# A change to a kernel

A Trainium2 kernel in raw Bass. Each change is traced through the code before it is run; then its result is given, and at the end why.

## The inputs

From the reference program:

~~~python
kernel_name = 'mk_seq_postln_d2_jaxref_r4_8a5948'
~~~

The reference program's inputs, by name, type and shape:

~~~text
L0_attn_x: float32 [4, 1024, 256]
L0_attn_Wq: float32 [256, 256]
L0_attn_Wk: float32 [256, 256]
L0_attn_Wv: float32 [256, 512]
L0_attn_Wg: float32 [256, 512]
L0_attn_Wgk1: float32 [256, 16]
L0_attn_Wgk2: float32 [16, 256]
L0_attn_bgk2: float32 [256]
L0_attn_Wo: float32 [512, 256]
L0_attn_rms_w: float32 [128]
L0_ffn_ln_gamma: float32 [256]
L0_ffn_ln_beta: float32 [256]
L0_ffn_router_w: float32 [8, 256]
L0_ffn_gate_up_w: float32 [8, 1536, 256]
L0_ffn_down_w: float32 [8, 256, 768]
L0_ffn_shared_gate_up_w: float32 [512, 256]
L0_ffn_shared_down_w: float32 [256, 256]
L1_attn_Wq: float32 [512, 256]
L1_attn_bq: float32 [512]
L1_attn_Wk: float32 [512, 256]
L1_attn_bk: float32 [512]
L1_attn_Wv: float32 [256, 256]
L1_attn_bv: float32 [256]
L1_attn_Wo: float32 [256, 256]
L1_attn_bo: float32 [256]
L1_attn_head_norm_w: float32 [16, 16]
L1_attn_lq1: float32 [16, 16]
L1_attn_lk1: float32 [16, 16]
L1_attn_lq2: float32 [16, 16]
L1_attn_lk2: float32 [16, 16]
L1_ffn_Wr: float32 [256, 8]
L1_ffn_Wi: float32 [8, 256, 256]
L1_ffn_Wo: float32 [8, 256, 256]
~~~

## The kernel

This version passes the check below. Parts that the changes do not touch are left out, as marked.

~~~python
from collections import namedtuple
from contextlib import ExitStack
import numpy as np
import concourse.bass as bass
from concourse import mybir
F32 = mybir.dt.float32
BF16 = mybir.dt.bfloat16
F32R = mybir.dt.float32r
I32 = mybir.dt.int32
U32 = mybir.dt.uint32
NT = 71
ALU = mybir.AluOpType
# ... lines 13 to 51 left out
    return e.activation(dst, tmp, ACT.Exp, scale=-0.5)
# ... lines 53 to 61 left out
    S = GLA(K.banks[0])
# ... lines 63 to 89 left out
    ST8 = sb("S", [128, 2, 2, 4, 128])
# ... lines 91 to 740 left out
def moe(nc, A, K, PS, D, own, before):
    ctx = ExitStack()
    S = MOE(K.banks[1])
# ... lines 744 to 1287 left out
    def pe(e):
# ... lines 1289 to 1296 left out
        def turn(t):
# ... lines 1298 to 1313 left out
        turn(AHEAD)
        up(AHEAD)
        turn(AHEAD + 1)
# ... lines 1317 to 1323 left out
        for t in range(AHEAD + 1, 8):
            if t < 7:
                turn(t + 1)
# ... lines 1327 to 1339 left out
            for k in HALF:
                a = e.matmul(PS[:, 6 + i, :], ONE[:], W.squares[i][:, k, :], start=k == 0, stop=k == 1)
            a.then_inc(S.pe_ww, 1)
        def up_place(s):
            return e.value_load(TI[0:1, s:s + 1], min_val=0, max_val=7 * 6144)
        def down_place(s):
            return e.value_load(TI[0:1, 72 + s:73 + s], min_val=0, max_val=7 * 3072)
        def down_rows(s, r):
            b, h, l = 3 * ((s + 1) % 2) + 2, HTH[s % 2], HTL[s % 2]
            if s == 0:
                e.wait_ge(S.m_ld_down, 128)
            if s + 2 >= NT:
                e.wait_ge(S.yo, s - 1)
            o = PS[:, b, 0:256]
            for i in range(6):
                if i in (0, 4):
                    e.wait_ge(S.ht, 2 * s + 1 + i // 4)
                for part in HALF:
                    e.matmul(o, h[:, 128 * i:128 * i + 128], high(r, 1536 * part + 256 * i, 256), start=i + part == 0, stop=False)
            for i in range(6):
                if i in (0, 4):
                    e.wait_ge(S.htl, 2 * s + 1 + i // 4)
                a = e.matmul(o, l[:, 128 * i:128 * i + 128], high(r, 256 * i, 256), start=False, stop=i == 5)
            a.then_inc(S.pe_dn, 1)
        turn_rows(0)
        turn_rows(1)
        down(7)
        e.wait_ge(S.te, 1)
        e.wait_ge(S.m_ld_we, 128)
        first = up_place(0)
        for s in range(NT + 2):
            b0, b1 = 3 * (s % 2), 3 * ((s + 1) % 2)
            if s < NT:
                r = first
                for c in HALF:
                    if s > 1:
                        e.wait_ge(S.htl, 2 * (s - 2) + 1 + c)
                    up_rows(PS[:, b0 + c, :], s, r, c)
                if s == 0:
                    e.wait_ge(S.sxa, 16)
                    up_rows(PS[:, 2, :], 0, r, 2).then_inc(S.pe_up, 1)
            if 0 < s < NT - 1:
                turn_rows(s + 1)
            if s + 1 < NT:
                first = up_place(s + 1)
            if s > 1:
                last = down_place(s - 2)
            if 0 < s < NT:
                if s > 2:
                    e.wait_ge(S.yo, s - 2)
                up_rows(PS[:, b0 + 2, :], s, r, 2).then_inc(S.pe_up, 1)
            if s == NT:
                row_lengths(0)
                row_lengths(1)
                e.wait_ge(S.hh, NT)
                down_rows(s - 2, last)
            if 0 < s <= NT:
                for i in range(6):
                    if i in (0, 4):
                        e.wait_ge(S.hs, 2 * s - 1 + i // 4)
                    a = e.transpose(PS[:, b1 + i // 4, 128 * (i % 4):128 * (i % 4) + 128], HI[:, 128 * i:128 * i + 128], idn[:])
                a.then_inc(S.pe_ht, 1)
            if s > 1 and s != NT:
                down_rows(s - 2, last)
    def done(e):
        e.wait_ge(K.cleared, 1)
        e.wait_ge(S.yo, NT)
        e.wait_ge(S.ww_cs, 3)
        e.wait_ge(y_st[0], nth(NT - 1))
        e.wait_ge(y_st[1], nth(NT - 2))
    side = dict(ahead_loads=ahead_loads, ahead_experts=ahead_experts, turned_x=turned_x, silu=silu, gate_up=gate_up, add_shared=add_shared,
                turn_x=turn_x, shared_up=shared_up, shared_down=shared_down)
    return namedtuple("Stage", "pe dve act pool sp done side")(pe, dve, act, pool, sp, done, namedtuple("Side", side)(**side))
ROPE = group("""r_ld_mrc r_mrc r_ld_v r_x0 r_x1 r_x2 r_x3 r_x4 r_x5 r_x6 r_x7 r_vs0 r_vs1 r_pp0 r_pp1 r_pp2
    r_vhi r_vlo r_mv r_rs r_nm r_xn pe_rx r_xhi r_xlo pe_ab tt r_sum r_hi r_lo r_lop pe_val r_val r_ones""")
F16 = mybir.dt.float16
FIRST = [("moments", 0, i) for i in QUAD] + [("root", 0, 0), ("norm", 0, 0)] + [("moments", 1, i) for i in QUAD] + [("turn", 0, 0), ("root", 1, 0), ("norm", 1, 0)]
on_pool = lambda i: i % 4 == 2
def low_made(S, i):
    made = [on_pool(n) for n in range(i + 1)]
# ... lines 1420 to 1426 stand in the diff
def rope(nc, A, K, PS, D, own, before):
    ctx = ExitStack()
    S = ROPE(K.banks[0])
    sb = lambda n, s, d=F32: ctx.enter_context(nc.sbuf_tensor(n, s, d))
    X = K.X
    XH, XO = sb("XH", [128, 2, 4096], F32R), sb("XO", [128, 2, 4096], F32R)
    NMR = sb("NMR", [128, 4])
    W = K.W
    WWH, WWL, CS = W.high, W.low, W.tables
    WV1, BV = sb("WV1", [128, 2, 256]), sb("BV", [128, 256])
    WVH, WVL = sb("WVH", [128, 2, 256], F32R), sb("WVL", [128, 2, 256], F32R)
    VS = [sb(f"VS{i}", [128, 4, 288]) for i in range(2)]
    BB = sb("BB", [128, 2, 4])
    NP = 3
    TT = [sb(f"TT{i}", [128, 4, 512]) for i in range(NP)]
    PP = [sb(f"PP{i}", [128, 2, 2, 512], F16) for i in range(NP)]
    x_in = D.XR[128:4224, :].rearrange("(p t) d -> p t d", p=128)
    x_ld, vs_st, pp_st = (S.r_x0, S.r_x1, S.r_x2, S.r_x3, S.r_x4, S.r_x5, S.r_x6, S.r_x7), (S.r_vs0, S.r_vs1), (S.r_pp0, S.r_pp1, S.r_pp2)
    nth = lambda t: 16 * (t // 2 + 1)
    place = lambda i: (i // 8, i // 2 % 2, i % 2, i // 4 % 2)
    ctx.close()
    def sp(e, fetch_first):
        leave(e, K, before)
        def residual(g):
            e.dma_start(X[:, 4 * g:4 * g + 4, :], x_in[:, 4 * g:4 * g + 4, :]).then_inc(x_ld[g], 16)
        residual(0)
        for d, n in ((BB, "bqk"), (WV1, "wv1"), (BV, "bv")):
            e.dma_start(d[:], A[n]).then_inc(S.r_ld_v, 16)
        for g in range(1, 8):
            residual(g)
        e.dma_start(K.MRF[:], A["c_mrc"]).then_inc(S.r_ld_mrc, 16)
        def store(i):
            b, qi, c, hf = place(i)
            e.wait_ge(*low_made(S, i))
            e.dma_start(D.PARTS[qi, b, c, :, :, 512 * hf:512 * hf + 512].rearrange("f p s -> p f s"),
                        PP[i % NP][:].rearrange("p a h s -> p (a h) s")).then_inc(pp_st[i % NP], 16)
        for i in range(32):
            if i > 0:
                store(i - 1)
            if i == 12:
                e.wait_ge(K.cleared, 2)
                for z, n in enumerate((3, 3, 2)):
                    e.wait_ge(pp_st[z], 16 * n)
            if 12 <= i < 27:
                fetch_first(e, (i - 12) // 5, (i - 12) % 5)
            if i % 4 == 3:
                b, q = i // 8, i // 4 % 2
                e.wait_ge(S.r_val, i // 2 + 1)
                e.dma_start(D.VP[b][:, 4 * q:4 * q + 4, :], VS[q][:]).then_inc(vs_st[q], 16)
        store(31)
    def pool(e):
        leave(e, K, before)
        clear(e, K, K.banks[1], 2)
        for i in range(32):
            z = TT[i % NP]
            for h, op in ((0, ALU.subtract), (1, ALU.add)):
                e.wait_ge(S.tt, 2 * i + h + 1)
                e.tensor_tensor(z[:, h, :], z[:, h, :], z[:, 2 + h, :], op).then_inc(S.r_sum, 1)
            for what, g, _ in ahead(i, 0):
                if what == "norm":
                    e.wait_ge(S.r_rs, g + 1)
                    e.wait_ge(S.r_xn, g)
                    e.tensor_tensor(NMR[:], K.ST[:, 0:4, 1], K.RS[:, 0:4], ALU.mult).then_inc(S.r_nm, 1)
            if i >= 1 and on_pool(i - 1):
                u = (i - 1) % NP
                e.wait_ge(S.r_hi, i - 1 + 1)
                e.tensor_tensor(PP[u][:, 1, :, :], TT[u][:, 0:2, :], PP[u][:, 0, :, :], ALU.subtract).then_inc(S.r_lop, 1)
    def act(e):
        leave(e, K, before)
        def sums(g, pair):
            e.wait_ge(x_ld[g], 16)
            for j in pair:
                c = 512 * g + 256 * (j % 2)
                n = own.act.on(e.activation(XH[:, j // 2, c:c + 256], X[:, 4 * g + j, :], ACT.Copy, accum_out=K.ST[:, j, 0:1]))
            return n
        def squares(g, pair):
            for j in pair:
                c = 512 * g + 256 * (j % 2)
                n = own.act.on(e.activation(XH[:, j // 2, c:c + 256], X[:, 4 * g + j, :], ACT.Square, bias=K.ST[:, j, 1:2], accum_out=K.ST[:, j, 2:3]))
            return n
        def bring(what, g, i):
            if what == "moments" and g > 1:
                if i < 2:
                    n = sums(g, (2 * i, 2 * i + 1))
                if i == 1:
                    e.wait_ge(own.act.sem, n)
                    n = own.act.on(e.activation(K.ST[:, 0:4, 1], K.ST[:, 0:4, 0], ACT.Copy, scale=-1.0 / 256))
                    e.wait_ge(own.act.sem, n)
                if i > 1:
                    n = squares(g, (2 * i - 4, 2 * i - 3))
                if i == 3:
                    e.wait_ge(own.act.sem, n)
            if what == "norm" and g > 1:
                e.wait_ge(S.r_nm, g - 1)
                for j in QUAD:
                    a = e.activation(X[:, 4 * g + j, :], X[:, 4 * g + j, :], ACT.Identity, bias=NMR[:, j:j + 1], scale=K.RS[:, j:j + 1])
                a.then_inc(S.r_xn, 1)
            if what == "root":
                if g < 2:
                    e.wait_ge(S.r_mv, g + 1)
                    if g == 1:
# ... lines 1528 to 1533 stand in the diff
                for k in HALF:
                    e.wait_ge(S.pe_rx, 2 * g + k + 1)
                    e.activation(XH[:, k, c], PS[:, 6 + k, :], ACT.Copy).then_inc(S.r_xhi, 1)
        def high(i):
            e.wait_ge(S.r_sum, 2 * i + 2)
            if i >= NP:
                e.wait_ge(pp_st[i % NP], 16 * (i // NP))
            e.activation(PP[i % NP][:, 0, :, :], TT[i % NP][:, 0:2, :], ACT.Copy).then_inc(S.r_hi, 1)
        e.preload_act_table_set("natural_log_exp_and_others")
        for what, g, i in FIRST:
            bring(what, g, i)
        e.wait_ge(S.r_ld_v, 48)
        e.activation(WVH[:], WV1[:], ACT.Copy).then_inc(S.r_vhi, 1)
        bring("moments", 2, 0)
        bring("moments", 2, 1)
        for i in range(32):
            for what, g, j in ahead(i, 0):
                bring(what, g, j)
            if i > 0:
                high(i - 1)
            if i == 3:
                e.wait_ge(S.r_ld_mrc, 16)
                e.activation(K.MR[:], K.MRF[:], ACT.Copy).then_inc(S.r_mrc, 1)
        high(31)
    def dve(e):
        leave(e, K, before)
        def bring(what, g, i):
            xs = [X[:, 4 * g + j, :] for j in range(4)]
            if what == "moments" and g < 2:
                e.wait_ge(x_ld[g], 16)
                own.dve.on(e.bn_stats(K.ST[:, i, :], xs[i]))
                if i == 3:
                    e.wait_ge(own.dve.sem, own.dve.n)
                    for j in QUAD:
                        a = e.bn_aggr(K.MV[:, j, :], K.ST[:, j, :])
                    a.then_inc(S.r_mv, 1)
            if what == "norm" and g < 2:
                e.wait_ge(S.r_rs, g + 1)
                xs = [X[:, 4 * g + j, :] for j in QUAD]
                layernorm_apply(e, K, xs, xs)[-1].then_inc(S.r_xn, 1)
            if what == "turn":
                c = slice(512 * g, 512 * g + 512)
                for k in HALF:
                    e.wait_ge(S.r_xhi, 2 * g + k + 1)
                    e.tensor_tensor(XO[:, k, c], PS[:, 6 + k, :], XH[:, k, c].bitcast(F32), ALU.subtract).then_inc(S.r_xlo, 1)
        def low(i):
            e.wait_ge(S.r_hi, i + 1)
            e.tensor_tensor(PP[i % NP][:, 1, :, :], TT[i % NP][:, 0:2, :], PP[i % NP][:, 0, :, :], ALU.subtract).then_inc(S.r_lo, 1)
        for q in HALF:
            e.memset(VS[q][:], 1.0).then_inc(S.r_ones, 1)
        for what, g, i in FIRST:
            bring(what, g, i)
        for i in range(32):
            b, qi, c, hf = place(i)
            ka = 2 * (i % 3)
            for h in HALF:
                for o, f in ((0, h), (1, 1 - h)):
                    e.wait_ge(S.pe_ab, 2 * i + o + 1)
                    if i >= NP:
                        e.wait_ge(S.r_sum, 2 * (i - NP) + h + 1)
                        e.wait_ge(*low_made(S, i - NP))
                    a = e.scalar_tensor_tensor(out=TT[i % NP][:, 2 * o + h, :], in0=PS[:, ka + o, :], scalar=BB[:, qi, 2 * c + o:2 * c + o + 1],
                                               in1=CS[qi][:, f, 512 * hf:512 * hf + 512], op0=ALU.add, op1=ALU.mult)
                a.then_inc(S.tt, 1)
            if i == 1:
                e.wait_ge(S.r_vhi, 1)
                e.tensor_tensor(WVL[:], WV1[:], WVH[:].bitcast(F32), ALU.subtract).then_inc(S.r_vlo, 1)
            if i > 1 and not on_pool(i - 2):
                low(i - 2)
            for what, g, j in ahead(i, 0):
                bring(what, g, j)
            if i % 4 == 3:
                j = i // 4
                for h in HALF:
                    e.wait_ge(S.pe_val, 2 * j + h + 1)
                    if j > 1:
                        e.wait_ge(vs_st[hf], 16 * (j // 2))
                    else:
                        e.wait_ge(S.r_ones, 2)
                    e.tensor_tensor(
# ... lines 1614 to 1617 left out
    def pe(e):
        leave(e, K, before)
        idn = K.IDN
        def bring(what, g, i):
            if what == "turn":
                for k in HALF:
                    e.wait_ge(S.r_xn, g + 1)
# ... lines 1625 to 1633 left out
        for i in range(32):
            b, qi, c, hf = place(i)
# ... lines 1636 to 1679 left out
def attention(nc, A, K, PS, D, own, before, keep):
    S = ATT(K.banks[1])
# ... lines 1682 to 1776 left out
    def turn(key, sem, value, bank=None):
# ... lines 1778 to 1781 left out
    for w, s, c, k in steps():
        b = w // 8 - 1
        if c == "m" and unit_at(w, k):
            v, u = unit_at(w, k)
            turn(("max", v, u), S.mx, NU * v + u + 1)
        if c == "r" and -1 <= w < 31:
            turn(("rows", w + 1), S.mhi, w + 2)
        if c == "h" and w >= 1:
            turn(("heads", w - 1), S.ohs, w)
# ... lines 1791 to 1793 left out
        if c == "end":
# ... lines 1795 to 1798 left out
            if s in joins.get(w, ()):
                turn(("matrix", joins[w][s]), M.clo, 2 * joins[w][s] + 2)
    turn(("heads", 31), S.ohs, 32, 0)
    for k in HALF:
        turn(("join", k), S.pj, 13 + k, 0)
    for q in HALF:
        turn(("out", q), S.op, 13 + q, 0)
# ... lines 1806 to 2273 left out
    S, T = at.M, at.S
# ... lines 2275 to 2522 left out
        small.update(NALL=sb("NALL", [128, 32, 256], F32, room))
        room.close()
        small.update(W=turned_weights(lambda n, s, d: sb(n, s, d, room)))
        room.close()
        small.update(E=sb("E", [128, 4, 4, 512], F32, room))
        room.close()
        small.update(ZH=sb("ZH", [128, 2, 4096], F32R))
        small.update(LGA=sb("LGA", [128, 32, 8], F32, first), X=None, QK=None, MRF=None, MR=None,
                     WSS=sb("WSS", [128, 24], F32, first), WSC=sb("WSC", [128, 24], F32, first), GBN=sb("GBN", [128, 2], F32, first),
                     banks=[[ctx.enter_context(nc.semaphore(f"s{i}_{j}")) for j in range(n)] for i, n in enumerate((64, 60, 22))],
                     left=ctx.enter_context(nc.semaphore("left")), cleared=ctx.enter_context(nc.semaphore("cleared")),
                     gathered=[ctx.enter_context(nc.semaphore(f"gathered{i}")) for i in range(3)], added=[ctx.enter_context(nc.semaphore(f"added{i}")) for i in range(2)])
# ... lines 2535 to 2650 left out
~~~

## The check

Each version is built for the chip and then run in the instruction-level simulator with its race detector on. The run must end, and the outputs must be finite and agree with the reference within bounds. A version can fail by a data race, a semaphore race, a deadlock, NaN or inf, wrong values, a read of memory that it has not written, or a refusal by the build. The simulator fills memory that was never written with NaN and refuses most reads of bytes that still belong to an earlier tile. The race detector takes semaphore waits and drains, with what follows from them, as order. Queue order serves between TensorE's matmuls and transposes, except in the row-tile case below; on another engine it does not order a compute instruction's write after an earlier compute instruction's read, whatever the distance. It also counts as data races, when nothing orders them, two engines on one PSUM bank and 32-partition quadrant, reads included; two matmuls from different row tiles of one tiling mode into one bank and quadrant; and two Pool instructions in which different Q7 cores both read or both write the same 16 partitions, the cores being counted from each operand's start partition. A wait on an engine's compute instruction covers its earlier compute instructions. Most reads of SBUF or PSUM bytes last written under another tensor's name are refused, padding included.

## Change 1, to the kernel above

~~~diff
--- before.py
+++ after.py
@@ -1420,7 +1420,7 @@
     return (S.r_lop, made.count(True)) if on_pool(i) else (S.r_lo, made.count(False))
 def ahead(i, place):
     g, k = (i + 1) // 4 + 2, (i + 1) % 4
-    todo = [("turn", i // 4 + 1, 0)] if i % 4 == place and i < 28 else []
+    todo = [("turn", i // 4 + 1, 0)] if i == 1 or (i % 4 == place and 4 <= i < 28) else []
     if g < 8:
         todo += ([("moments", g, 0), ("moments", g, 1)], [("moments", g, 2), ("moments", g, 3), ("root", g, 0)], [("norm", g, 0)], [])[k]
     return todo
@@ -1528,6 +1528,8 @@
                         e.wait_ge(S.r_xn, 1)
                     rsqrt(e, own.act, K, K.RS[:, 0:4], K.MV[:, 0:4, 1], K.LV[:, 0:4], 1.0, 0).then_inc(S.r_rs, 1)
                 else:
+                    if g == 2:
+                        e.wait_ge(S.r_xn, 2)
                     rsqrt(e, own.act, K, K.RS[:, 0:4], K.ST[:, 0:4, 2], K.LV[:, 0:4], 1.0 / 256, 0).then_inc(S.r_rs, 1)
             if what == "turn":
                 c = slice(512 * g, 512 * g + 512)
~~~

### Trace

1. The diff, hunk by hunk.
 - Hunk 1, `ahead`: the entry `("turn", i // 4 + 1, 0)` now appears at i == 1 and at `i % 4 == place and 4 <= i < 28`. It concerns PSUM banks 6 and 7, XH/XO columns 512:1024, and pe_rx, r_xhi, r_xlo.
 - Hunk 2, act `root`: for g == 2 it adds `e.wait_ge(S.r_xn, 2)` ahead of the rsqrt that writes K.LV and K.RS.

2. Turn schedule, place 0. Before: i=0,4,...,24 gave g=1,2,...,7. After: i=1 gives 1//4+1 = 1, and i=4,...,24 give 2,...,7. Each group still comes once and in order, so `2 * g + k + 1` keeps its counts: turn 1 waits pe_rx 3 and 4. At i=28 nothing is added, as before. The visible callers pool, act and dve all pass place 0. The PE loop body is left out; if it calls `ahead`, turn 1 falls at i=1 there for any place.

3. Is group 1 turned in time? `place(i)` gives b=0, hf=0 for i=0..3 and hf=1 for i=4..7, so group 1 columns are first needed at i=4. Value product j=0 is consumed at dve i=3 and should need group 0. Turn 1 at i=1 precedes both. The PE waits on XH/XO are left out, but the totals they can name are unchanged.

4. What did the old turn at act i=0 order? It waited pe_rx 3, which PE produces after `e.wait_ge(S.r_xn, g + 1)` = 2, so root 2 followed dve's layernorm of group 1. Without it, can root 2 overwrite K.RS while dve reads it? `ahead(0)` has g=2, k=1: moments 2, moments 3, root. The added wait sits directly before that rsqrt, and r_xn 2 comes from the last instruction of `layernorm_apply` for group 1. Closed by hunk 2.

5. K.LV: group 1's Exp reads it and group 2's rsqrt rewrites it, both on act. The old chain went through PE. Now r_xn 2 implies dve's `e.wait_ge(S.r_rs, g + 1)` = 2, raised by that Exp. The new wait restores this order too.

6. The squares of group 2 at act i=0 now run before the r_xn 2 wait. They write XH columns 1024:1536 and `K.ST[:, j, 2:3]`. dve's bn_aggr reads of K.ST finish before r_mv 2, which act waited for at root 1. The sums of group 2 already wrote K.ST before the loop, outside the old chain. The body of `layernorm_apply` is left out; its inputs are expected to be MV and RS. The squares' bias comes from act's own write, followed by `e.wait_ge(own.act.sem, n)`. No printed conflict.

7. r_xn is raised by dve (1, 2) and then by act (3 onward). Could act's increment meet the wait for 2? Act's norm 2 comes at i=1, after root 2's wait for 2, and after r_nm 1, for which pool waits `S.r_xn, g` = 2. The increments are ordered, so there is no semaphore race.

8. Trip i=1, lists `[turn 1, norm 2]`. Act: turn 1 waits pe_rx 3, 4; norm 2 waits r_nm 1; then high(0) waits r_sum 2. Pool i=1: tt 3 and 4, then r_rs 3 (act at i=0) and r_xn 2, giving NMR. dve i=1: pe_ab 3 and 4, tt 3 and 4, WVL on r_vhi 1 (raised before act's loop), then turn 1 on r_xhi 3 and 4. high(0) now follows turn 1; does anything before it need r_hi 1? dve's low(0) is at i=2 and store(0) waits for that. Pool's first low is for i=2, at its trip 3. No printed cycle.

9. Banks 6 and 7: turn 0 leaves them after r_xlo 2 in FIRST, and turn 1 refills them on PE. Act reads before dve: dve waits r_xhi per bank. Products use `ka = 2 * (i % 3)`, banks 0 to 5. Could the j=0 value product on PE precede turn 1 in the same banks? dve consumes it at i=3 and WVL is made only at dve i=1, so a PE place after trip 1 is natural, but those PE lines are left out. If it stood before turn 1, a cycle or bank conflict could arise; nothing printed shows that.

10. Later trips: i=4 gives turn 2 and squares of group 3, as before. Group 2's XH scratch is long finished, and norm 2 at i=1 supplies r_xn 3.

11. Weighing: the riskiest access is root 2's write of K.RS against dve's group 1 normalisation, closed by the added `e.wait_ge(S.r_xn, 2)`. The remaining doubt is the unprinted PE order of turn 1 and the first value product. Forecast: the version passes.

Verdict before the run: it passes the check (chance of passing: 83 in 100).

### Result

The version passed the check. It also gave the right result on a Trainium2 chip.

## Why change 1 passed

A near version failed with a data race:

~~~text
RaceCondition: Single-core race (core 0)
WRITE(RS) without proper synchronization with prior op READ(RS) which is DVE instruction #1618, but this WRITE is only synchronized with DVE instructions through #1615.
Prior Instruction I-13436 : DVE TensorScalarPtr wait:S[s0_19]>=2 out=[dt.float32@X_set+1024:[[8192, 128], [1, 256]]] in=[dt.float32@X_set+1024:[[8192, 128], [1, 256]], dt.float32@MV_set:[[8, 128], [1, 1]], dt.float32@RS_set:[[4, 128], [1, 1]]] op0=AluOpType.subtract reverse0=False op1=AluOpType.mult reverse1=False apply_transpose=False is_tensor_scalar_addr=False is_scalar_tensor_tensor=False is_tensor_tensor_scan=False negate_second_output=False 
[cut]
~~~

From that version to this one:

~~~diff
--- before.py
+++ after.py
@@ -1529,4 +1529,6 @@
                     rsqrt(e, own.act, K, K.RS[:, 0:4], K.MV[:, 0:4, 1], K.LV[:, 0:4], 1.0, 0).then_inc(S.r_rs, 1)
                 else:
+                    if g == 2:
+                        e.wait_ge(S.r_xn, 2)
                     rsqrt(e, own.act, K, K.RS[:, 0:4], K.ST[:, 0:4, 2], K.LV[:, 0:4], 1.0 / 256, 0).then_inc(S.r_rs, 1)
             if what == "turn":
~~~

Moving turn 1 from i=0 to i=1 takes away the order between dve's group 1 normalisation, which reads K.RS, and act's rsqrt for group 2, which rewrites it. In the kernel before the change act's trip 0 began with turn 1, whose `e.wait_ge(S.pe_rx, 2 * g + k + 1)` with g=1 waits for the PE. The PE's turn waits `e.wait_ge(S.r_xn, g + 1)` = 2, which the last group 1 normalisation raises. Act's root for g=2 came later in that trip. After hunk 1, `ahead(0, 0)` gives only moments 2, moments 3 and root for g=2, and squares wait on nothing from dve. Hunk 2's `e.wait_ge(S.r_xn, 2)`, placed directly before that rsqrt, restores the order.

The near version lacks only this wait. Its message names WRITE(RS) against READ(RS) by DVE instruction #1618, a TensorScalarPtr (I-13436) that waits for a semaphore to reach 2, works in place on X_set at +1024 and reads MV_set and RS_set. The write is ordered only with DVE instructions through #1615. That instruction is likely the first of the four group 1 normalisations: offset 1024 is 4·256, the start of `X[:, 4 * g + j, :]` at g=1, j=0. The deciding rule, that only waits, drains and what follows from them count as order between engines, comes from the check; the message shows it applied.

The trace in hindsight. The forecast was right. Step 4 decided it: it asked whether root 2 could overwrite K.RS under dve's reads and closed this with the added wait, the pair that the near run reports. Step 5's K.LV order holds too, but the step is wrong that the new wait had to restore it. Both accesses are act's, which alone would not order a write after an earlier read, but act's `e.wait_ge(own.act.sem, n)` after the last squares of group 2 stands before that rsqrt and covers act's earlier instructions, group 1's Exp included, with or without hunk 2. Step 7 holds: r_xn 1 and 2 come from dve, and act's increment for group 2 follows act's wait for 2. Steps 6 and 9 rested on left-out lines, the body of `layernorm_apply` and the PE's trip order; step 3 guessed at the PE's waits. The message confirms MV and RS as operands of the normalisation, and the pass settles for the simulator that no cycle or bank conflict arises from the PE order.

To carry over. When a step that waits on another engine is moved later in one engine's queue, list the writes that stay before its new place and check which of them relied on that wait, through other engines too, for an earlier reader of a shared single buffer such as K.RS.
